# A change to a kernel

A Trainium2 kernel in Tile for eight cores. Each change is traced through the code before it is run; then its result is given, and at the end why.

## The inputs

From the reference program:

~~~python
kernel_name = 'mk_decoder_postln_d1_seqx_r8_98181a'
~~~

The reference program's inputs, by name, type and shape, before any split over the cores:

~~~text
x: bfloat16 [16, 128, 128]
ctx_1024: bfloat16 [16, 128, 128]
L0_attn_Wq: bfloat16 [128, 128]
L0_attn_bq: bfloat16 [128]
L0_attn_Wk: bfloat16 [128, 128]
L0_attn_bk: bfloat16 [128]
L0_attn_Wv: bfloat16 [128, 128]
L0_attn_bv: bfloat16 [128]
L0_attn_Wo: bfloat16 [128, 128]
L0_attn_bo: bfloat16 [128]
L0_attn_rel_k: bfloat16 [41, 8]
L0_attn_rel_v: bfloat16 [41, 8]
L0_xattn_Wq: bfloat16 [128, 128]
L0_xattn_bq: bfloat16 [128]
L0_xattn_Wk: bfloat16 [128, 128]
L0_xattn_bk: bfloat16 [128]
L0_xattn_Wv: bfloat16 [128, 128]
L0_xattn_bv: bfloat16 [128]
L0_xattn_Wo: bfloat16 [128, 128]
L0_xattn_bo: bfloat16 [128]
L0_ffn_router_w: bfloat16 [128, 8]
L0_ffn_router_b: bfloat16 [8]
L0_ffn_sw1: bfloat16 [128, 256]
L0_ffn_sb1: bfloat16 [256]
L0_ffn_sw2: bfloat16 [256, 128]
L0_ffn_sb2: bfloat16 [128]
L0_ffn_rw1: bfloat16 [8, 128, 256]
L0_ffn_rb1: bfloat16 [8, 256]
L0_ffn_rw2: bfloat16 [8, 256, 128]
L0_ffn_rb2: bfloat16 [8, 128]
~~~

## The kernel

This version passes the check below.

~~~python
import concourse.bass as bass
from concourse import mybir
BF = mybir.dt.bfloat16
F32 = mybir.dt.float32
I32 = mybir.dt.int32
ACTF = mybir.ActivationFunctionType
ALU = mybir.AluOpType
EN = mybir.EngineType
WARM = {'xT_p': 8, 'WTv_p': 1, 'x1T_p_1': 1, 'r2_0': 1, 'lg_1': 1, 'y_1': 1}
EPS = 1e-5
SCALE = 8.0 ** -0.5
ALL = [list(range(8))]
def input_shard_spec():
    s = (("core_a", "core_b", "hbm"), None, None)
    return {"x": s, "ctx_1024": s}
def V(t, p0, np_, off, dims):
    pst = t.ap[0][0]
    return bass.AP(t.tensor, t.offset + p0 * pst + off, [[pst, np_]] + [list(d) for d in dims])
def kernel(tc, ins, outs):
    nc = tc.nc
    out = outs[0][:, :, :]
    g_ = lambda k: ins[k][tuple(slice(None) for _ in ins[k].shape)]
    A = "L0_attn_"
    X = "L0_xattn_"
    FF = "L0_ffn_"
    sb = tc.alloc_tile_pool(name="sb", bufs=1)
    dr = tc.alloc_tile_pool(name="dr", bufs=1, space=bass.MemoryType.DRAM)
    psp = tc.alloc_tile_pool(name="ps", bufs=1, space=bass.MemoryType.PSUM)
    def st(shape, dt, name):
        return sb.tile(shape, dt, name=name)
    def mm(o, lhsT, rhs, start, stop):
        nc.tensor.matmul(o, lhsT=lhsT, rhs=rhs, start=start, stop=stop, skip_group_check=True)
    ones = st([128, 512], BF, "ones")
    def ps(shape, dt, bank, name):
        t = psp.tile([128, 512], F32, offset=bank * 2048, name=name)
        for _ in range(WARM.get(name, 0)):
            mm(t[:], ones[:, 0:128], ones[:], True, True)
        v = t[:] if dt == F32 else t[:].bitcast(dt)
        n = 1
        for k in shape[1:]:
            n *= k
        v = v[0:shape[0], 0:n]
        if len(shape) > 2:
            names = "abcd"[:len(shape) - 1]
            v = v.rearrange(f"p ({' '.join(names)}) -> p {' '.join(names)}", **dict(zip(names, shape[1:])))
        return v
    sy, gp, ve, sc = nc.sync, nc.gpsimd, nc.vector, nc.scalar
    AX = mybir.AxisListType.X
    col = lambda k: g_(k).rearrange("(n o) -> n o", o=1)
    bc = lambda k: g_(k).rearrange("(o n) -> o n", o=1).to_broadcast([128, g_(k).shape[0]])
    xt = st([128, 2, 128], BF, "xt")
    ctxt = st([128, 2, 128], BF, "ctxt")
    W = st([128, 8, 128], BF, "W")
    bcol = st([128, 4], BF, "bcol")
    bbc = st([128, 4, 128], BF, "bbc")
    relk_in = st([41, 8], BF, "relk_in")
    V2 = st([128, 128, 9], BF, "V2")
    rw_in = st([128, 8], BF, "rw_in")
    rbb_in = st([128, 8], BF, "rbb_in")
    rw = st([128, 8], BF, "rw")
    rbb = st([128, 8], BF, "rbb")
    b1p = st([128, 128], BF, "b1p")
    rb2p = st([128, 128], BF, "rb2p")
    w1 = st([128, 9, 256], BF, "w1")
    w2 = st([128, 9, 2, 128], BF, "w2")
    relv = dr.tile([255, 9], BF, name="relv")
    rv = g_(A + "rel_v")
    ident = st([128, 128], BF, "ident")
    m16 = st([128, 16], F32, "m16")
    M16 = st([128, 16, 64], BF, "M16")
    m4 = st([128, 4], F32, "m4")
    mj = st([128, 4], F32, "mj")
    mb = st([128, 2], F32, "mb")
    mneg = st([128, 128], BF, "mneg")
    vx = st([128, 2, 16, 9], BF, "vx")
    vS = st([128, 2, 16, 9], BF, "vS")
    wgtP = [st([128, 128], BF, f"wgtP{u}") for u in range(2)]
    def prologue_loads():
        ve.memset(ones[:], 1.0)
        gp.memset(ident[:], 1.0)
        gp.affine_select(out=ident[:], in_=ident[:], pattern=[[-1, 128]], compare_op=ALU.is_equal,
                         fill=0.0, base=0, channel_multiplier=1)
        gp.memset(m16[:], 1.0)
        gp.affine_select(out=m16[:], in_=m16[:], pattern=[[-8, 16]], compare_op=ALU.is_ge,
                         fill=0.0, base=0, channel_multiplier=1)
        gp.affine_select(out=m16[:], in_=m16[:], pattern=[[8, 16]], compare_op=ALU.is_ge,
                         fill=0.0, base=7, channel_multiplier=-1)
        sy.dma_start(out=xt[:], in_=g_("x").rearrange("b q e -> q b e"))
        sc.dma_start(out=W[:, 0, :], in_=g_(A + "Wq"))
        sy.dma_start(out=W[:, 1, :], in_=g_(A + "Wk"))
        sc.dma_start(out=relk_in[:], in_=g_(A + "rel_k"))
        sy.dma_start(out=bcol[:, 0:1], in_=col(A + "bq"))
        sy.dma_start(out=bcol[:, 1:2], in_=col(A + "bk"))
        sy.dma_start(out=W[:, 2, :], in_=g_(A + "Wv"))
        sy.dma_start(out=W[:, 3, :], in_=g_(A + "Wo"))
        gp.dma_start(out=relv[107:148, 0:8], in_=rv)
        gp.dma_start(out=relv[0:107, 0:8], in_=rv[0:1, :].to_broadcast([107, 8]))
        gp.dma_start(out=relv[148:255, 0:8], in_=rv[40:41, :].to_broadcast([107, 8]))
        gp.dma_start(out=relv[:, 8:9].rearrange("r o -> o r"), in_=ones[0:1, 0:255])
        sy.dma_start(out=bbc[:, 0, :], in_=bc(A + "bv"))
        sy.dma_start(out=ctxt[:], in_=g_("ctx_1024").rearrange("b q e -> q b e"))
        sy.dma_start(out=W[:, 5, :], in_=g_(X + "Wk"))
        sy.dma_start(out=W[:, 6, :], in_=g_(X + "Wv"))
        sy.dma_start(out=W[:, 4, :], in_=g_(X + "Wq"))
        sy.dma_start(out=W[:, 7, :], in_=g_(X + "Wo"))
        ve.tensor_copy(out=M16[:], in_=V(m16, 0, 128, 0, [[1, 16], [0, 64]]))
        ve.tensor_reduce(out=m4[:], in_=m16[:].rearrange("p (a i) -> p i a", i=4), axis=AX, op=ALU.add)
        for s in range(4):
            ve.tensor_reduce(out=mj[:, s:s + 1], in_=m16[:, 4 * (3 - s):4 * (3 - s) + 4], axis=AX, op=ALU.add)
        ve.tensor_reduce(out=mb[:], in_=m16[:].rearrange("p (a b c) -> p b a c", b=2, c=2),
                         axis=mybir.AxisListType.XY, op=ALU.add)
        gp.memset(b1p[:], 0.0)
        gp.memset(rb2p[:], 0.0)
        gp.memset(mneg[:], 0.0)
        gp.affine_select(out=mneg[:], in_=mneg[:], pattern=[[1, 128]], compare_op=ALU.is_ge,
                         fill=-1e30, base=0, channel_multiplier=-1)
    def late_loads():
        gp.memset(vS[:], 1.0)
        gp.dma_start(out=bbc[:, 1, :], in_=bc(A + "bo"))
        gp.dma_start(out=bcol[:, 2:3], in_=col(X + "bq"))
        gp.dma_start(out=bcol[:, 3:4], in_=col(X + "bk"))
        gp.dma_start(out=bbc[:, 2, :], in_=bc(X + "bv"))
        gp.dma_start(out=bbc[:, 3, :], in_=bc(X + "bo"))
        gp.memset(vx[:], 1.0)
        for u in range(2):
            gp.memset(wgtP[u][:], 0.0)
            gp.memset(wgtP[u][:, 8:9], 1.0)
        sy.dma_start(out=rw_in[:], in_=g_(FF + "router_w"))
        sy.dma_start(out=rbb_in[:], in_=bc(FF + "router_b"))
        gp.tensor_scalar(out=rw[:], in0=rw_in[:], scalar1=0.5, scalar2=None, op0=ALU.mult)
        gp.tensor_scalar(out=rbb[:], in0=rbb_in[:], scalar1=0.5, scalar2=None, op0=ALU.mult)
        sy.dma_start(out=b1p[0:16, :], in_=g_(FF + "rb1").rearrange("e (c n) -> (e c) n", c=2))
        sy.dma_start(out=b1p[16:18, :], in_=g_(FF + "sb1").rearrange("(c n) -> c n", c=2))
        sy.dma_start(out=rb2p[0:8, :], in_=g_(FF + "rb2"))
        sy.dma_start(out=rb2p[8:9, :], in_=g_(FF + "sb2").rearrange("(o n) -> o n", o=1))
        sy.dma_start(out=V2[:].rearrange("k q d -> k (q d)"),
                     in_=bass.AP(relv.tensor, relv.offset, [[9, 128], [1, 128 * 9]]))
        sy.dma_start(out=w1[:, 8, :], in_=g_(FF + "sw1"))
        rw1 = g_(FF + "rw1").rearrange("e d h -> d e h")
        rw2 = g_(FF + "rw2").rearrange("e (c h) d -> h e c d", c=2)
        for k in range(2):
            s_ = slice(4 * k, 4 * k + 4)
            sy.dma_start(out=w1[:, s_, :], in_=rw1[:, s_, :])
        sy.dma_start(out=w2[:, 8, :, :], in_=g_(FF + "sw2").rearrange("(c h) d -> h c d", c=2))
        for e in range(8):
            sy.dma_start(out=w2[:, e, :, :], in_=rw2[:, e])
    xT = st([128, 2, 128], BF, "xT")
    WT = st([128, 8, 128], BF, "WT")
    relk = st([41, 16, 8], BF, "relk")
    relp = st([128, 256], BF, "relp")
    kS = st([128, 2, 128], BF, "kS")
    qT = st([128, 2, 2, 64], BF, "qT")
    qB = st([128, 2, 16, 2, 64], BF, "qB")
    q_p = [None, None]
    def proj_self():
        xT_p = ps([128, 2, 128], BF, 0, "xT_p")
        for b in range(2):
            nc.tensor.transpose(xT_p[:, b, :], xt[:, b, :], ident[:])
        ve.tensor_copy(out=xT[:], in_=xT_p[:])
        WTa_p = ps([128, 2, 128], BF, 1, "WTa_p")
        for i in range(2):
            nc.tensor.transpose(WTa_p[:, i, :], W[:, i, :], ident[:])
            sc.copy(out=WT[:, i, :], in_=WTa_p[:, i, :])
        ve.tensor_copy(out=relk[:], in_=V(relk_in, 0, 41, 0, [[0, 16], [1, 8]]))
        for u in range(2):
            q_p[u] = ps([128, 2, 64], F32, 4 + u, f"q_p{u}")
            mm(q_p[u][:], WT[:, 0, :], xT[:, :, 64 * u:64 * u + 64], True, True)
        k_p = ps([128, 2, 128], F32, 6, "k_p")
        mm(k_p[:].rearrange("p b q -> p (b q)"), WT[:, 1, :], xT[:].rearrange("e b q -> e (b q)"), True, True)
        relp_p = ps([128, 41], F32, 2, "relp_p")
        mm(relp_p[:], relk[:].rearrange("r h d -> r (h d)"), ident[0:41, 0:41], True, True)
        sc.activation(kS[:], k_p[:], ACTF.Identity, bias=bcol[:, 1:2])
        sc.copy(out=relp[:, 107:148], in_=relp_p[:])
        gp.tensor_copy(out=relp[:, 0:107], in_=relp[:, 107:108].to_broadcast([128, 107]))
        gp.tensor_copy(out=relp[:, 148:256], in_=relp[:, 147:148].to_broadcast([128, 108]))
        for u in range(2):
            ve.tensor_scalar(out=qT[:, u], in0=q_p[u][:], scalar1=bcol[:, 0:1], scalar2=None, op0=ALU.add)
            for i in range(2):
                ve.tensor_tensor(out=V(qB, 0, 128, 2048 * u + 32 * i, [[128, 16], [64, 2], [1, 32]]),
                                 in0=V(qT, 0, 128, 128 * u + 32 * i, [[0, 16], [64, 2], [1, 32]]),
                                 in1=V(M16, 0, 128, 32 * i, [[64, 16], [0, 2], [1, 32]]), op=ALU.mult)
    def prep_v_T():
        t = ps([128, 2, 128], BF, 6, "WTv_p")
        for i in range(2):
            nc.tensor.transpose(t[:, i, :], W[:, 2 + i, :], ident[:])
        sc.copy(out=WT[:, 2:4, :], in_=t[:])
    def prep_v():
        v_p = ps([128, 2, 128], F32, 7, "v_p")
        for b in range(2):
            mm(v_p[:, b, :], xT[:, b, :], WT[:, 2, :], b == 0, True)
        ve.tensor_tensor(out=vS[:, :, :, 0:8], in0=v_p[:].rearrange("p b (h d) -> p b h d", d=8),
                         in1=V(bbc, 0, 128, 0, [[0, 2], [8, 16], [1, 8]]), op=ALU.add)
    WoR = st([128, 8, 8, 16], BF, "WoR")
    Wo2 = st([128, 8, 2, 128], BF, "Wo2")
    def prep_wo_a():
        sc.copy(out=WoR[:], in_=V(W, 0, 128, 3 * 128, [[1, 8], [0, 8], [8, 16]]))
    def prep_wo_b():
        t = ps([128, 8, 128], BF, 6, "Wo2_p")
        for d in range(8):
            nc.tensor.transpose(t[:, d, :], WoR[:, d].rearrange("p a h -> p (a h)"), ident[:])
        for b in range(2):
            ve.tensor_scalar(out=Wo2[:, :, b, :], in0=t[:], scalar1=mb[:, b:b + 1], scalar2=None, op0=ALU.mult)
    ctxT = st([128, 2, 128], BF, "ctxT")
    kX = st([128, 2, 128], BF, "kX")
    def prep_x_a():
        t = ps([128, 6, 128], BF, 4, "WTx_p")
        for b in range(2):
            nc.tensor.transpose(t[:, b, :], ctxt[:, b, :], ident[:])
        for i in (1, 2, 0, 3):
            nc.tensor.transpose(t[:, 2 + i, :], W[:, 4 + i, :], ident[:])
        sc.copy(out=ctxT[:], in_=t[:, 0:2])
        sc.copy(out=WT[:, 4:8, :], in_=t[:, 2:6])
    def prep_x_b():
        t2 = ps([128, 2, 2, 128], F32, 5, "kvx_p")
        mm(t2[:, 0].rearrange("p b q -> p (b q)"), WT[:, 5, :], ctxT[:].rearrange("e b q -> e (b q)"), True, True)
        mm(t2[:, 1], ident[:], V(bbc, 0, 128, 256, [[0, 2], [1, 128]]), False, False)
        for b in range(2):
            mm(t2[:, 1, b, :], ctxT[:, b, :], WT[:, 6, :], False, True)
        sc.activation(kX[:], t2[:, 0], ACTF.Identity, bias=bcol[:, 3:4])
        sc.copy(out=vx[:, :, :, 0:8], in_=t2[:, 1].rearrange("p b (h d) -> p b h d", d=8))
    class Unit:
        def __init__(s, u, sfx=""):
            s.u, s.sfx, s.b0 = u, sfx + str(u), 4 * u
            s.P = s.st([128, 64, 32], BF, "P")
        def st(s, shape, dt, name):
            return st(shape, dt, name + "_" + s.sfx)
        def ps(s, shape, dt, k, name):
            return ps(shape, dt, s.b0 + k, name + "_" + s.sfx)
        def scores(s, j):
            u = s.u
            S = s.ps([128, 16, 32], F32, j, f"S{j}")
            for b in range(2):
                mm(V(S, 0, 128, 16 * b, [[1, 16], [32, 16]]), kS[:, b, :], qB[:, u, :, b, 16 * j:16 * j + 16], b == 0, False)
            for qq in range(16):
                q = 64 * u + 16 * j + qq
                mm(S[:, qq, :], relp[:, 127 - q:255 - q], V(qB, 0, 128, 2048 * u + 16 * j + qq, [[64, 2], [128, 16]]),
                   False, qq == 15)
            sc.activation(s.P[:, 16 * j:16 * j + 16, :], S[:], ACTF.Exp, scale=SCALE)
        def rel_mm(s, k):
            if k == 0:
                s.B = [s.ps([128, 8, 4, 9], F32, i, f"B{i}") for i in range(2)]
            for g in range(8):
                mm(s.B[k][:, g], s.P[:, 32 * k + 4 * g:32 * k + 4 * g + 4, :].rearrange("k q m -> k (q m)"),
                   V(V2, 0, 128, 9 * (124 - 64 * s.u - 32 * k - 4 * g), [[1, 36]]), g == 0, True)
        def rel_norm(s):
            rB = s.st([128, 16], F32, "rB")
            s.Bn = s.st([128, 64, 8], BF, "Bn")
            rm = s.st([128, 4, 16], F32, "rm")
            for k in range(2):
                ve.reciprocal(out=rB[:, 8 * k:8 * k + 8], in_=s.B[k][:, :, 0, 8])
                yield
            ve.tensor_tensor(out=rm[:], in0=V(rB, 0, 128, 0, [[0, 4], [1, 16]]),
                             in1=V(mj, 0, 128, 0, [[1, 4], [0, 16]]), op=ALU.mult)
            yield
            for k in range(2):
                ve.tensor_tensor(out=V(s.Bn, 0, 128, 256 * k + 24, [[-8, 4], [32, 8], [1, 8]]),
                                 in0=V(s.B[k], 0, 128, 0, [[9, 4], [36, 8], [1, 8]]),
                                 in1=V(rm, 0, 128, 8 * k, [[16, 4], [1, 8], [0, 8]]), op=ALU.mult)
                yield
        def val_mm(s):
            s.O = s.ps([128, 16, 2, 9], F32, 2, "O")
            for h in range(16):
                mm(s.O[:, h], V(s.P, 0, 128, h, [[16, 128]]), vS[:, :, h, :], h == 0, h == 15)
        def norm(s, O, tag):
            rO = s.st([128, 16], F32, "rO" + tag)
            ve.reciprocal(out=rO[:], in_=O[:, :, 0, 8])
            yield
            s.On = s.st([128, 2, 16, 8], BF, "On" + tag)
            ve.tensor_tensor(out=s.On[:], in0=V(O, 0, 128, 0, [[9, 2], [18, 16], [1, 8]]),
                             in1=V(rO, 0, 128, 0, [[0, 2], [1, 16], [0, 8]]), op=ALU.mult)
            yield
        def r1_pre(s):
            u = s.u
            s.r = s.ps([128, 128], F32, 3, "r1")
            mm(s.r[:], ident[:], bbc[:, 1, :], True, False)
            for b in range(2):
                mm(s.r[64 * b:64 * b + 64], xT[:, b, 64 * u:64 * u + 64], ident[:], False, False)
        def r1_rel(s):
            for d in range(8):
                for b in range(2):
                    mm(s.r[64 * b:64 * b + 64], V(s.Bn, 0, 128, d, [[8, 64]]), Wo2[:, d, b, :], False, False)
        def onT(s, bank, tag, eng):
            t = s.ps([128, 2, 128], BF, bank, "OT_p" + tag)
            for b in range(2):
                nc.tensor.transpose(t[:, b], s.On[:, b].rearrange("p h d -> p (h d)"), ident[:])
            s.OT = s.st([128, 2, 64], BF, "OT" + tag)
            eng(out=s.OT[:], in_=V(t, 0, 128, 0, [[129, 2], [2, 64]]))
            yield
        def r_out(s, w):
            mm(s.r[:], s.OT[:].rearrange("p b q -> p (b q)"), WT[:, w, :], False, True)
        def ln(s, dst, tag):
            r = s.r
            stats = s.st([128, 6], F32, "st" + tag)
            mv = s.st([128, 2], F32, "mv" + tag)
            ve.bn_stats(out=stats[:], in_=r[:])
            yield
            ve.bn_aggr(out=mv[:], in_=stats[:])
            yield
            vv = s.st([128, 1], F32, "ve" + tag)
            w = s.st([128, 1], F32, "w" + tag)
            a = s.st([128, 1], F32, "a" + tag)
            ve.tensor_scalar(out=vv[:], in0=mv[:, 1:2], scalar1=EPS, scalar2=64.0 / 9.0, op0=ALU.add, op1=ALU.mult)
            yield
            ve.tensor_scalar(out=w[:].bitcast(I32), in0=vv[:].bitcast(I32), scalar1=-0.5, scalar2=float(0x5F3759DF),
                             op0=ALU.mult, op1=ALU.add)
            yield
            ve.scalar_tensor_tensor(out=a[:], in0=w[:], scalar=vv[:], in1=w[:], op0=ALU.mult, op1=ALU.mult)
            yield
            ve.scalar_tensor_tensor(out=a[:], in0=a[:], scalar=-10.0 / 3.0, in1=a[:], op0=ALU.add, op1=ALU.mult)
            yield
            ve.scalar_tensor_tensor(out=a[:], in0=a[:], scalar=5.0, in1=w[:], op0=ALU.add, op1=ALU.mult)
            yield
            ve.tensor_scalar(out=dst, in0=r[:], scalar1=mv[:, 0:1], scalar2=a[:], op0=ALU.subtract, op1=ALU.mult)
            yield
        def ln1(s):
            s.x1 = s.st([128, 128], BF, "x1")
            return s.ln(s.x1[:], "a")
        def x1_T(s):
            t = s.ps([128, 128], BF, 2, "x1T_p")
            nc.tensor.transpose(t[:], s.x1[:], ident[:])
            s.x1T = s.st([128, 128], BF, "x1T")
            ve.tensor_copy(out=s.x1T[:], in_=t[:])
        def xq(s):
            qp = s.ps([128, 128], F32, 2, "xq_p")
            mm(qp[:], WT[:, 4, :], s.x1T[:], True, True)
            s.qX = s.st([128, 4, 128], BF, "qX")
            ve.scalar_tensor_tensor(out=s.qX[:], in0=V(qp, 0, 128, 0, [[0, 4], [1, 128]]), scalar=bcol[:, 2:3],
                                    in1=V(m4, 0, 128, 0, [[1, 4], [0, 128]]), op0=ALU.add, op1=ALU.mult)
        def xmask(s, gs):
            if 0 in gs:
                s.XS = {}
            for g in gs:
                s.XS[g] = s.ps([128, 2, 4, 64], F32, g, f"XS{g}")
                mm(s.XS[g][:], ident[:], V(mneg, 0, 128, 64 * s.u, [[0, 8], [1, 64]]), True, False)
        def xs(s, gs):
            for g in gs:
                pr = slice(32 * g, 32 * g + 32)
                for b in range(2):
                    mm(s.XS[g][:, b], kX[pr, b, :], s.qX[pr, :, 64 * b:64 * b + 64], False, b == 1)
        def xexp(s, gs):
            if 0 in gs:
                s.PX = s.st([128, 4, 4, 64, 2], BF, "PX")
            for g in gs:
                sc.activation(V(s.PX, 0, 128, 512 * g, [[1, 2], [128, 4], [2, 64]]), s.XS[g][:], ACTF.Exp, scale=SCALE)
        def xo(s, gs):
            if 0 in gs:
                s.XO = s.ps([128, 16, 2, 9], F32, 0, "XO")
            for g in gs:
                for h in range(4 * g, 4 * g + 4):
                    mm(s.XO[:, h], s.PX[:, g, h % 4].rearrange("k q b -> k (q b)"), vx[:, :, h, :], h == 0, False)
        def r2_pre(s):
            s.r = s.ps([128, 128], F32, 2, "r2")
            mm(s.r[:], ident[:], bbc[:, 3, :], True, False)
            mm(s.r[:], ident[:], s.x1[:], False, False)
        def ln2(s):
            s.x2 = s.st([128, 128], BF, "x2")
            return s.ln(s.x2[:], "b")
        def x2_T(s):
            t = s.ps([128, 128], BF, 3, "x2T_p")
            nc.tensor.transpose(t[:], s.x2[:], ident[:])
            s.x2T = s.st([128, 128], BF, "x2T")
            ve.tensor_copy(out=s.x2T[:], in_=t[:])
        def router_mm(s):
            s.lg = s.ps([128, 8], F32, 3, "lg")
            mm(s.lg[:], s.x2T[:], rw[:], True, False)
            mm(s.lg[:], ident[:], rbb[:], False, True)
        def router1(s):
            s.m8 = s.st([128, 8], F32, "m8")
            ve.max(out=s.m8[:], in_=s.lg[:])
            s.mk = s.st([128, 8], F32, "mk")
            ve.tensor_scalar(out=s.mk[:], in0=s.lg[:], scalar1=s.m8[:, 1:2], scalar2=None, op0=ALU.is_ge)
            s.th = s.st([128, 8], F32, "th")
            sc.activation(s.th[:], s.lg[:], ACTF.Tanh, scale=-1.0, bias=s.m8[:, 0:1])
        def router2(s):
            th, mk = s.th, s.mk
            om = s.st([128, 8], F32, "om")
            ve.tensor_scalar(out=om[:], in0=th[:], scalar1=-1.0, scalar2=-1.0, op0=ALU.mult, op1=ALU.add)
            yield
            ve.reciprocal(out=om[:], in_=om[:])
            yield
            ex = s.st([128, 8], F32, "ex")
            sm = s.st([128, 1], F32, "sm")
            ve.scalar_tensor_tensor(out=ex[:], in0=th[:], scalar=-1.0, in1=om[:], op0=ALU.add, op1=ALU.mult,
                                    accum_out=sm[:])
            yield
            ve.reciprocal(out=sm[:], in_=sm[:])
            yield
            ve.scalar_tensor_tensor(out=wgtP[s.u][:, 0:8], in0=ex[:], scalar=sm[:], in1=mk[:], op0=ALU.mult, op1=ALU.mult)
            yield
        def wb_mm(s):
            s.wb = s.ps([128, 8, 128], BF, 2, "wb_p")
            w = wgtP[s.u]
            for e in range(8):
                nc.tensor.transpose(s.wb[:, e, :], w[:, e:e + 1].to_broadcast([128, 128]), ident[:])
            wT_p = s.ps([128, 128], BF, 3, "wT_p")
            nc.tensor.transpose(wT_p[:], w[:], ident[:])
            s.wT = s.st([128, 128], BF, "wT")
            ve.tensor_copy(out=s.wT[:], in_=wT_p[:])
        CH = [[16, 17, 0, 1], [2, 3, 4, 5], [6, 7, 8, 9], [10, 11, 12, 13], [14, 15]]
        def h_bias(s, k):
            c = s.CH[k]
            if k == 0:
                s.h = [None] * 5
                s.G = s.st([128, 18, 128], BF, "G")
                s.Gs = s.st([128, 16, 128], BF, "Gs")
            s.h[k] = s.ps([128, 4, 128], F32, k % 2, f"h{k}")
            if k == 0:
                mm(s.h[k][:, 0:2], b1p[:], V(ident, 0, 128, 16, [[1, 2], [0, 128]]), True, False)
                mm(s.h[k][:, 2:4], b1p[:], V(ident, 0, 128, 0, [[1, 2], [0, 128]]), False, False)
            else:
                mm(s.h[k][:, 0:len(c)], b1p[:], V(ident, 0, 128, c[0], [[1, len(c)], [0, 128]]), True, False)
        def h_mm(s, k):
            c = s.CH[k]
            for i, n in enumerate(c):
                mm(s.h[k][:, i, :], w1[:, n // 2, 128 * (n % 2):128 * (n % 2) + 128], s.x2T[:], False, i == len(c) - 1)
        def gelu(s, k):
            c = s.CH[k]
            if k == 0:
                sc.activation(s.G[:, 16:18], s.h[k][:, 0:2], ACTF.Gelu)
                sc.activation(s.G[:, 0:2], s.h[k][:, 2:4], ACTF.Gelu)
            else:
                sc.activation(s.G[:, c[0]:c[0] + len(c)], s.h[k][:, 0:len(c)], ACTF.Gelu)
        def gs(s, k):
            c = s.CH[k][2:] if k == 0 else s.CH[k]
            n, e, m = c[0], c[0] // 2, len(c) // 2
            ve.tensor_tensor(out=s.Gs[:, n:n + 2 * m].rearrange("p (e c) t -> p e c t", c=2),
                             in0=s.G[:, n:n + 2 * m].rearrange("p (e c) t -> p e c t", c=2),
                             in1=V(s.wb, 0, 128, 128 * e, [[128, m], [0, 2], [1, 128]]), op=ALU.mult)
        def y_pre(s):
            s.r = s.ps([128, 128], F32, 3, "y")
            mm(s.r[:], ident[:], s.x2[:], True, False)
            mm(s.r[:], s.wT[:], rb2p[:], False, False)
        def down(s, k):
            for n in s.CH[k]:
                e, c = divmod(n, 2)
                mm(s.r[:], (s.G if e == 8 else s.Gs)[:, n, :], w2[:, e, c, :], False, n == 15)
        def ln3(s):
            return s.ln(fin[:, s.u, :], "c")
    fin = st([128, 2, 128], BF, "fin")
    def run(*gens):
        gens = list(gens)
        while gens:
            for g in list(gens):
                try:
                    next(g)
                except StopIteration:
                    gens.remove(g)
    def act_table(func):
        t = st([128, 1], F32, "tbl")
        sc.activation(t[:], m16[:, 0:1], func)
    cp_a = lambda out, in_: sc.copy(out=out, in_=in_)
    cp_v = lambda out, in_: ve.tensor_copy(out=out, in_=in_)
    with tc.manual_schedule(engines={EN.PE, EN.Activation, EN.DVE, EN.Pool, EN.SP}):
        prologue_loads()
        proj_self()
        late_loads()
        prep_v_T()
        prep_wo_a()
        a, c = Unit(0), Unit(1)
        a.scores(0)
        a.scores(1)
        prep_v()
        a.scores(2)
        prep_wo_b()
        a.scores(3)
        c.scores(0)
        a.rel_mm(0)
        a.rel_mm(1)
        a.val_mm()
        run(a.rel_norm())
        c.scores(1)
        prep_x_a()
        a.r1_pre()
        a.r1_rel()
        run(a.norm(a.O, "a"))
        c.scores(2)
        prep_x_b()
        run(a.onT(0, "a", cp_v))
        c.scores(3)
        a.r_out(3)
        c.rel_mm(0)
        c.rel_mm(1)
        c.val_mm()
        run(a.ln1(), c.rel_norm())
        run(c.norm(c.O, "a"))
        c.r1_pre()
        a.xmask([0])
        c.r1_rel()
        a.x1_T()
        run(c.onT(0, "a", cp_v))
        a.xq()
        c.r_out(3)
        a.xmask([1, 3])
        run(c.ln1())
        a.xs([0, 1, 3])
        a.xmask([2])
        a.xs([2])
        a.xexp([0, 1, 3, 2])
        c.x1_T()
        c.xmask([0, 1])
        c.xq()
        c.xmask([3])
        a.xo([0, 1, 3])
        a.xo([2])
        c.xs([0, 1, 3])
        c.xmask([2])
        c.xs([2])
        c.xexp([0, 1, 3, 2])
        act_table(ACTF.Gelu)
        a.r2_pre()
        run(a.norm(a.XO, "b"))
        run(a.onT(1, "b", cp_v))
        a.r_out(7)
        a.h_bias(0)
        c.xo([0, 1])
        a.h_bias(1)
        c.xo([3, 2])
        c.r2_pre()
        run(a.ln2(), c.norm(c.XO, "b"))
        run(c.onT(1, "b", cp_a))
        c.r_out(7)
        c.h_bias(0)
        a.x2_T()
        a.router_mm()
        a.h_mm(0)
        a.router1()
        a.gelu(0)
        a.h_mm(1)
        a.gelu(1)
        c.h_bias(1)
        a.h_bias(2)
        a.h_mm(2)
        a.gelu(2)
        run(c.ln2(), a.router2())
        a.h_bias(3)
        a.h_mm(3)
        a.gelu(3)
        c.x2_T()
        c.router_mm()
        c.h_mm(0)
        c.router1()
        c.gelu(0)
        a.h_bias(4)
        a.h_mm(4)
        a.gelu(4)
        a.wb_mm()
        c.h_mm(1)
        c.gelu(1)
        a.y_pre()
        def a_gs():
            for k in range(5):
                a.gs(k)
                yield
        run(c.router2(), a_gs())
        c.h_bias(2)
        c.h_mm(2)
        c.gelu(2)
        a.down(0)
        a.down(1)
        c.wb_mm()
        a.down(2)
        a.down(3)
        c.h_bias(3)
        c.h_mm(3)
        c.gelu(3)
        a.down(4)
        c.h_bias(4)
        c.h_mm(4)
        c.gelu(4)
        c.y_pre()
        c.gs(0)
        c.down(0)
        c.gs(1)
        c.down(1)
        def tail():
            for k in range(2, 5):
                c.gs(k)
                c.down(k)
                yield
                yield
        run(a.ln3(), tail())
        run(c.ln3())
    every = st([128, 8, 2, 128], BF, "every")
    with tc.collective(replica_groups=ALL, shared_outs=[every[:]], sems=1) as cc:
        (recv,) = cc.sems
        cc.remote_dma_broadcast_einops(every[:].rearrange("p r u d -> p r (u d)"), fin[:].rearrange("p u d -> p (u d)"),
                                       remote_sem=recv, repeat="R p f -> S p R f")
        cc.wait_inc(recv, 16, acquire=[every[:]])
    for b in range(2):
        for u in range(2):
            eng = nc.sync if (b + u) % 2 == 0 else nc.scalar
            eng.dma_start(out=out.rearrange("(r b) (u q) d -> b u q r d", b=2, u=2)[b, u],
                          in_=every[64 * b:64 * b + 64, :, u, :])
    psp.release()
    dr.release()
    sb.release()
~~~

## The check

Each version is built for the chip and then run in the instruction-level simulator with its race detector on. The run must end, and the outputs must be finite and agree with the reference within bounds. A version can fail by a data race, a semaphore race, a deadlock, NaN or inf, wrong values, a read of memory that it has not written, or a refusal by the build. The simulator fills memory that was never written with NaN and refuses most reads of bytes that still belong to an earlier tile. Tile gives a tile its slot at its first write; tiles of one tag take their slots in the order in which the code first writes them, while other ready work may be reordered; a deadlock over slots is found when the kernel is built. The race detector takes semaphore waits and drains, with what follows from them, as order. Queue order serves between TensorE's matmuls and transposes, except in the row-tile case below; on another engine it does not order a compute instruction's write after an earlier compute instruction's read, whatever the distance. It also counts as data races, when nothing orders them, two engines on one PSUM bank and 32-partition quadrant, reads included; two matmuls from different row tiles of one tiling mode into one bank and quadrant; and two Pool instructions in which different Q7 cores both read or both write the same 16 partitions, the cores being counted from each operand's start partition. A wait on an engine's compute instruction covers its earlier compute instructions. Most reads of SBUF or PSUM bytes last written under another tensor's name are refused, padding included.

## Change 1, to the kernel above

~~~diff
--- before.py
+++ after.py
@@ -8,6 +8,7 @@
 EN = mybir.EngineType
 WARM = {'xT_p': 8, 'WTv_p': 1, 'x1T_p_1': 1, 'r2_0': 1, 'lg_1': 1, 'y_1': 1}
 EPS = 1e-5
+LO, HI = 1e-25, 1e25
 SCALE = 8.0 ** -0.5
 ALL = [list(range(8))]
 def input_shard_spec():
@@ -220,8 +221,9 @@
         sc.copy(out=vx[:, :, :, 0:8], in_=t2[:, 1].rearrange("p b (h d) -> p b h d", d=8))
     class Unit:
         def __init__(s, u, sfx=""):
-            s.u, s.sfx, s.b0 = u, sfx + str(u), 4 * u
+            s.u, s.sfx, s.b0 = u, sfx + str(u), 0 if sfx else 4 * u
             s.P = s.st([128, 64, 32], BF, "P")
+            s.safe = bool(sfx)
         def st(s, shape, dt, name):
             return st(shape, dt, name + "_" + s.sfx)
         def ps(s, shape, dt, k, name):
@@ -235,7 +237,29 @@
                 q = 64 * u + 16 * j + qq
                 mm(S[:, qq, :], relp[:, 127 - q:255 - q], V(qB, 0, 128, 2048 * u + 16 * j + qq, [[64, 2], [128, 16]]),
                    False, qq == 15)
-            sc.activation(s.P[:, 16 * j:16 * j + 16, :], S[:], ACTF.Exp, scale=SCALE)
+            s.exp(s.P[:, 16 * j:16 * j + 16, :], S, j)
+        def exp(s, out, S, j):
+            if not s.safe:
+                sc.activation(out, S[:], ACTF.Exp, scale=SCALE)
+                return
+            n = s.n = getattr(s, "n", 0) + 1
+            Sb = s.st([128, 512], BF, f"Sb{n}")
+            Sf = V(S, 0, 128, 0, [[1, 512]])
+            ve.tensor_copy(out=Sb[:], in_=Sf)
+            t = ps([128, 4, 128], BF, 4, f"tp{n}_" + s.sfx)
+            mx = s.st([128, 4], BF, f"mx{n}")
+            for k in range(4):
+                nc.tensor.transpose(t[:, k], Sb[:, 128 * k:128 * k + 128], ident[:])
+            ve.tensor_reduce(out=mx[:], in_=t[:], axis=AX, op=ALU.max)
+            t2 = ps([128, 4, 128], BF, 5, f"tm{n}_" + s.sfx)
+            for k in range(4):
+                nc.tensor.transpose(t2[:, k], mx[:, k:k + 1].to_broadcast([128, 128]), ident[:])
+            mb_ = s.st([128, 512], BF, f"mb{n}")
+            ve.tensor_copy(out=mb_[:], in_=V(t2, 0, 128, 0, [[1, 512]]))
+            D = s.st([128, 512], F32, f"D{n}")
+            ve.tensor_tensor(out=D[:], in0=Sf, in1=mb_[:], op=ALU.subtract)
+            dims = [[x[0], x[1]] for x in S.ap[1:]]
+            sc.activation(out, V(D, 0, 128, 0, dims), ACTF.Exp, scale=SCALE)
         def rel_mm(s, k):
             if k == 0:
                 s.B = [s.ps([128, 8, 4, 9], F32, i, f"B{i}") for i in range(2)]
@@ -262,7 +286,8 @@
             for h in range(16):
                 mm(s.O[:, h], V(s.P, 0, 128, h, [[16, 128]]), vS[:, :, h, :], h == 0, h == 15)
         def norm(s, O, tag):
-            rO = s.st([128, 16], F32, "rO" + tag)
+            i = 2 * s.u + (tag == "b")
+            rO = s.st([128, 16], F32, "rO" + tag) if s.safe else rall[:, i]
             ve.reciprocal(out=rO[:], in_=O[:, :, 0, 8])
             yield
             s.On = s.st([128, 2, 16, 8], BF, "On" + tag)
@@ -341,7 +366,7 @@
             if 0 in gs:
                 s.PX = s.st([128, 4, 4, 64, 2], BF, "PX")
             for g in gs:
-                sc.activation(V(s.PX, 0, 128, 512 * g, [[1, 2], [128, 4], [2, 64]]), s.XS[g][:], ACTF.Exp, scale=SCALE)
+                s.exp(V(s.PX, 0, 128, 512 * g, [[1, 2], [128, 4], [2, 64]]), s.XS[g], g)
         def xo(s, gs):
             if 0 in gs:
                 s.XO = s.ps([128, 16, 2, 9], F32, 0, "XO")
@@ -437,6 +462,62 @@
         def ln3(s):
             return s.ln(fin[:, s.u, :], "c")
     fin = st([128, 2, 128], BF, "fin")
+    rall = st([128, 4, 16], F32, "rall")
+    rck = st([128, 2, 64], F32, "rck")
+    rok = st([128, 64], BF, "rok")
+    flag = st([1, 2], F32, "flag")
+    flagi = st([1, 1], I32, "flagi")
+    def check1():
+        rf = rall[:].rearrange("p a h -> p (a h)")
+        gp.tensor_scalar(out=rck[:, 0], in0=rf, scalar1=LO, scalar2=None, op0=ALU.is_ge)
+        gp.tensor_scalar(out=rck[:, 1], in0=rf, scalar1=HI, scalar2=None, op0=ALU.is_le)
+        gp.tensor_tensor(out=rok[:], in0=rck[:, 0], in1=rck[:, 1], op=ALU.mult)
+    def check2(bank):
+        t = ps([128, 64], F32, bank, "chk_p")
+        mm(t, ones[:, 0:128], rok[:], True, True)
+        return t
+    def check3(t):
+        ve.tensor_reduce(out=flag[:, 0:1], in_=t[0:1], axis=AX, op=ALU.min)
+        ve.tensor_scalar(out=flagi[:], in0=flag[:, 0:1], scalar1=127.5, scalar2=None, op0=ALU.is_ge)
+    def fallback():
+        for u in range(2):
+            s = Unit(u, "z")
+            for j in range(4):
+                s.scores(j)
+            s.rel_mm(0)
+            s.rel_mm(1)
+            s.val_mm()
+            run(s.rel_norm())
+            run(s.norm(s.O, "a"))
+            s.r1_pre()
+            s.r1_rel()
+            run(s.onT(0, "a", cp_v))
+            s.r_out(3)
+            run(s.ln1())
+            s.x1_T()
+            s.xq()
+            s.xmask([0, 1, 3, 2])
+            s.xs([0, 1, 3, 2])
+            s.xexp([0, 1, 3, 2])
+            s.xo([0, 1, 3, 2])
+            run(s.norm(s.XO, "b"))
+            s.r2_pre()
+            run(s.onT(1, "b", cp_v))
+            s.r_out(7)
+            run(s.ln2())
+            s.x2_T()
+            s.router_mm()
+            s.router1()
+            run(s.router2())
+            s.wb_mm()
+            s.y_pre()
+            for k in range(5):
+                s.h_bias(k)
+                s.h_mm(k)
+                s.gelu(k)
+                s.gs(k)
+                s.down(k)
+            run(s.ln3())
     def run(*gens):
         gens = list(gens)
         while gens:
@@ -517,6 +598,7 @@
         c.xo([3, 2])
         c.r2_pre()
         run(a.ln2(), c.norm(c.XO, "b"))
+        check1()
         run(c.onT(1, "b", cp_a))
         c.r_out(7)
         c.h_bias(0)
@@ -567,9 +649,11 @@
         c.h_bias(4)
         c.h_mm(4)
         c.gelu(4)
+        chk = check2(2)
         c.y_pre()
         c.gs(0)
         c.down(0)
+        check3(chk)
         c.gs(1)
         c.down(1)
         def tail():
@@ -579,7 +663,11 @@
                 yield
                 yield
         run(a.ln3(), tail())
-        run(c.ln3())
+        ok = nc.values_load(flagi[0:1, 0:1], engines=[EN.PE, EN.Activation, EN.DVE])
+        with tc.If(ok > 0) as cmp:
+            run(c.ln3())
+        with cmp.Else():
+            fallback()
     every = st([128, 8, 2, 128], BF, "every")
     with tc.collective(replica_groups=ALL, shared_outs=[every[:]], sems=1) as cc:
         (recv,) = cc.sems
~~~

### Trace

1. Hunks in order.
 - LO and HI are constants.
 - `Unit.__init__`: `b0` is 0 with a suffix, else 4u; new flag `safe`.
 - `scores` and `xexp` call a new `exp`. Its safe path uses Sb, mx, mb_, D and PSUM banks 4 and 5.
 - `norm` writes its reciprocal into `rall[:, i]` when not safe.
 - New tiles: rall, rck, rok, flag, flagi.
 - New functions: check1 (Pool), check2 (PE, bank 2), check3 (DVE) and fallback.
 - Schedule: check1 after c's second norm, check2(2) before `c.y_pre()`, check3 after `c.down(0)`, then `values_load` and an If/Else around `c.ln3()`.

2. `exp`, unsafe path. Units a and c have an empty suffix, so `safe` is False and the call is `sc.activation(out, S[:], ACTF.Exp, scale=SCALE)` with the old operands. `b0` is 0 for a and 4 for c, as before. The main path's attention is unchanged.

3. `rall` indices. `i = 2 * s.u + (tag == "b")` gives a "a" 0, a "b" 1, c "a" 2, c "b" 3. `rall[:, i]` is [128,16], matching `O[:, :, 0, 8]`. `V(rO, 0, 128, 0, [[0, 2], [1, 16], [0, 8]])` takes `t.offset`, so the slice's start (for i=3, element 48) is carried, and `t.ap[0][0]` is still the 64-element row. Each norm reads the row it has just written.

4. Is all of rall written before check1? In the schedule, a.norm(a.O), c.norm(c.O) and a.norm(a.XO,"b") come earlier, and `run(a.ln2(), c.norm(c.XO, "b"))` runs to its end on the line before `check1()`. All 64 columns are written. Pool reads after a DVE write of the same tile, a dependency Tile tracks, and nothing writes rall afterwards.

5. Pool operands. rck[:,0], rck[:,1] and rok are SBUF tiles starting at partition 0. The Trainium skill warns that a Pool instruction may read stale bytes that a different Q7 core wrote in the one before. Here core k reads and writes partitions 16k to 16k+15 in all three instructions, so no core touches another's share. No PSUM operand reaches Pool.

6. check2 on bank 2. Who held it? For a: S2, O, x1T_p, xq_p, XS2, r2, then wb_p. wb_p's last readers are the five `a.gs(k)`, all in `run(c.router2(), a_gs())`, well before. c's tiles sit in banks 4 to 7 and a's y in bank 3. So chk_p follows a dead tile, and the matmul's write depends on DVE's last wb read. Could another engine use bank 2 meanwhile? Neighbouring work is `c.gelu(4)` (bank 4), `c.y_pre()` (bank 7), `c.gs(0)` reading c.wb (bank 6), and a.r in bank 3. No collision.

7. Flag value. `mm(t, ones[:, 0:128], rok[:], True, True)` contracts 128 partitions: each of 64 columns is 128.0 if every reciprocal lies in [1e-25, 1e25]. `t[0:1]` is [1,64]; the min goes to flag[0,0], and 128 ≥ 127.5 gives 1 in int32. flag[:,1] is unwritten and also unread. The softmax sums of a version that passes are far inside this range, so the If arm should be taken.

8. The branch. `values_load` reads flagi on PE, Activation and DVE. The If arm uses DVE only. Does the Else arm use Pool or SP? Its methods scores through ln3 issue on tensor, scalar and vector; no `gp` or `sy` is inside Unit. The three engines cover it, and `cmp.Else()` directly follows. How If behaves inside `manual_schedule` is not shown in the printed lines; it rests on the builder.

9. After the branch, the remote DMA reads fin. fin[:,0] comes from a.ln3 outside; fin[:,1] from c.ln3 or from the fallback, which writes both slices. No unwritten read in either arm.

10. Fallback build: names and banks. sfx is "z0" or "z1", so names are distinct and no WARM key matches. Does a live tile get displaced? XO (0) is read by norm before h0; r2 (2) by ln2 before wb; wT_p (3) is copied out before y. The only outer PSUM tile alive into the branch is y_1 in bank 7, which the fallback never touches. No slot cycle is seen.

11. Fallback operands. `Sf` has [1,512] within one bank. Four bf16 transposes fill 1 KiB, with even unit-step runs, as the Trainium skill requires of 2-byte transposes. `D` takes one PSUM and one SBUF input, so the one-PSUM-input limit holds. `dims` for S is [32,16],[1,32]; for XS [256,2],[64,4],[1,64], matching PX's (2,4,64). `mx` is a bf16 output of a max reduce. Would a low-precision check refuse it? Max selects an existing bf16 value and accumulates nothing; the builder's exact test is not printed, so a small risk stays.

12. Fallback arithmetic. t[:,k] puts columns on partitions, the reduce takes the max over keys, and the broadcast transpose gives out[i,j] = mx[j], the per-column maximum. Subtracting it cancels between numerator and sum. The B normaliser uses the same P. Masked entries stay near -1e30 and become 0. The values would be right on either arm.

13. SBUF space. Base tiles including every: 46080 B. rall, rck, rok, flag and flagi: 960. Unit a or c: 4096 P, 1344 rB/Bn/rm, 1024 On, 512 OT, 480 ln, 512 x1 and x1T, 1024 qX, 4096 PX, 512 x2 and x2T, 192 router, 256 wT, 8704 G and Gs = 22752; two make 45504. Two safe units with rO: 45760. Each exp: 1024+32+1024+2048 = 4128; sixteen make 66048. Total 204352 against about 208 KiB usable (224 KiB less 16 KiB), leaving about 8,400 B. It fits with 32-byte padding.

14. Weighing. No ordering gap, bank clash or unwritten read was found on the executed path. The riskiest new access is chk_p in bank 2; it closes by `run(c.router2(), a_gs())` finishing wb's readers earlier. Residual doubt lies in the build: the If within the manual schedule and the bf16 max reduce. The forecast is a pass.

Verdict before the run: it passes the check (chance of passing: 75 in 100).

### Result

The version passed the check.

## Why change 1 passed

A near version deadlocked:

~~~text
concourse.bass_interp.DeadlockException: Deadlock detected!
Tile tp4_z0_1144 (needed by I-1146, InstMatmult from kernel.py::252) is waiting for a slot of tag 'offset=14336 bytes=2048 bufs=1 align_bytes=32' of pool 'ps' (bufs=1); all of that tag's slots are held by y_1_947.
If the tiles on a line above must be live at the same time, raise bufs= for their tag or give some of them another tag.
If tiles on the same bytes must be live at the same time, give one of them other bytes, for example with offset= or a larger ring window.
Core 0, ins I-1147, InstMatmult from kernel.py::252 deadlocked waiting for instruction I-1146, InstMatmult from kernel.py::252 to start in instruction I-1147
[cut]
~~~

From that version to this one:

~~~diff
--- before.py
+++ after.py
@@ -222,5 +222,5 @@
     class Unit:
         def __init__(s, u, sfx=""):
-            s.u, s.sfx, s.b0 = u, sfx + str(u), 4 * u
+            s.u, s.sfx, s.b0 = u, sfx + str(u), 0 if sfx else 4 * u
             s.P = s.st([128, 64, 32], BF, "P")
             s.safe = bool(sfx)
@@ -247,10 +247,10 @@
             Sf = V(S, 0, 128, 0, [[1, 512]])
             ve.tensor_copy(out=Sb[:], in_=Sf)
-            t = ps([128, 4, 128], BF, (s.b0 + j + 4) % 8, f"tp{n}_" + s.sfx)
+            t = ps([128, 4, 128], BF, 4, f"tp{n}_" + s.sfx)
             mx = s.st([128, 4], BF, f"mx{n}")
             for k in range(4):
                 nc.tensor.transpose(t[:, k], Sb[:, 128 * k:128 * k + 128], ident[:])
             ve.tensor_reduce(out=mx[:], in_=t[:], axis=AX, op=ALU.max)
-            t2 = ps([128, 4, 128], BF, (s.b0 + j + 4) % 8, f"tm{n}_" + s.sfx)
+            t2 = ps([128, 4, 128], BF, 5, f"tm{n}_" + s.sfx)
             for k in range(4):
                 nc.tensor.transpose(t2[:, k], mx[:, k:k + 1].to_broadcast([128, 128]), ident[:])
~~~

The easiest place to break was PSUM bank 7 across the branch. `c.y_pre()` fills y_1 with `s.ps([128, 128], F32, 3, "y")`, which is bank 4 + 3 = 7. Its reader `c.ln3()` sits in the If arm, so y_1 is still held when the Else arm is laid out.

The near version took `(s.b0 + j + 4) % 8` for its transposes. For u = 0, j = 3 that is (0 + 3 + 4) % 8 = 7. The message names this pair: tp4_z0 waits for offset=14336 = 7 × 2048, held by y_1. Likely the release depends on the reader in the other arm.

Three changed lines prevent it. Banks 4 and 5 are fixed for `t` and `t2`. `0 if sfx else 4 * u` keeps every other fallback tile in 0–3; with `4 * u`, unit z1 would place S3 in bank 7 as well (not run). The earlier owners of banks 0–5 have their last readers in code before the If, for instance `a.ln3()` for y_0 in bank 3.

The deciding rule, from the message, is that a slot must be freed before the next tile's first write. Before the branch, check2 reuses bank 2 after `run(c.router2(), a_gs())` has read wb. The near version yielded no program. No run shown establishes that the Else arm executed.

On a chip. No chip run of this version is shown, and a pass in the simulator leaves that open.

The trace in hindsight. Step 10 decided it: y_1 is the only outer PSUM tile alive into the branch, in bank 7, "which the fallback never touches". Recounting the fallback's banks gives 0–5, so this holds. Step 13's sum also recounts to 204352 bytes, leaving about 8,400.



Step 8 rested on unseen behaviour of If under `manual_schedule`, and step 11 on an unseen low-precision check of the bf16 max. The pass settles that the build accepts both. Step 7's "far inside this range" gave no figures. Step 12's values on the Else arm remain not shown by any run; if the flag was 1, that arm was only built.

To carry over. When an If/Else is added around the last reader of a PSUM tile at a fixed offset, list the banks still held at the branch and compute every bank the other arm takes, over all units and loop indices, modulo included.
